# A change to a kernel

A Trainium2 kernel in Tile for eight cores. Each change is traced through the code before it is run; then its result is given, and at the end why.

## The inputs

From the reference program:

~~~python
kernel_name = 'mk_xattn_ffn_d2_seqx_r8_50ddb7'
~~~

The reference program's inputs, by name, type and shape, before any split over the cores:

~~~text
x: bfloat16 [16, 256, 128]
ctx_512: bfloat16 [16, 64, 64]
L0_xattn_Wk: bfloat16 [128, 128]
L0_xattn_bk: bfloat16 [128]
L0_xattn_Wq: bfloat16 [128, 128]
L0_xattn_bq: bfloat16 [128]
L0_xattn_Wv: bfloat16 [128, 128]
L0_xattn_bv: bfloat16 [128]
L0_xattn_Wck: bfloat16 [64, 128]
L0_xattn_bck: bfloat16 [128]
L0_xattn_Wcq: bfloat16 [128, 128]
L0_xattn_bcq: bfloat16 [128]
L0_xattn_Wcv: bfloat16 [64, 128]
L0_xattn_bcv: bfloat16 [128]
L0_xattn_Wp: bfloat16 [128, 128]
L0_xattn_bp: bfloat16 [128]
L0_ffn_Wr: bfloat16 [128, 8]
L0_ffn_br: bfloat16 [8]
L0_ffn_W1: bfloat16 [8, 128, 128]
L0_ffn_b1: bfloat16 [8, 128]
L0_ffn_W2: bfloat16 [8, 128, 128]
L0_ffn_b2: bfloat16 [8, 128]
L1_xattn_Wq: bfloat16 [128, 128]
L1_xattn_bq: bfloat16 [128]
L1_xattn_Wk: bfloat16 [64, 128]
L1_xattn_bk: bfloat16 [128]
L1_xattn_Wv: bfloat16 [64, 128]
L1_xattn_bv: bfloat16 [128]
L1_ffn_wr: bfloat16 [8, 128]
L1_ffn_w1: bfloat16 [8, 128, 512]
L1_ffn_b1: bfloat16 [8, 512]
L1_ffn_w2: bfloat16 [8, 512, 128]
L1_ffn_b2: bfloat16 [8, 128]
~~~

## The kernel

This version passes the check below. Parts that the changes do not touch are left out, as marked.

~~~python
import concourse.bass as bass
import concourse.tile as tile
from concourse import mybir
BF = mybir.dt.bfloat16
F32 = mybir.dt.float32
I32 = mybir.dt.int32
U32 = mybir.dt.uint32
ACT = mybir.ActivationFunctionType
ALU = mybir.AluOpType
AX = mybir.AxisListType
ENG = mybir.EngineType
SHARD = ("core_a", "core_b", "hbm")
GROUPS = [list(range(8))]
CAP = 1280.0
NWARM = 4
SC = float(1.0 / 8.0 ** 0.5)
def input_shard_spec():
    return {"x": (SHARD, None, None), "ctx_512": (SHARD, None, None)}
def kernel(tc, ins, outs):
    nc = tc.nc
    x, ctx = ins["x"], ins["ctx_512"]
    out = outs[0]
    pid = nc.partition_id()
    with (
        tc.tile_pool(name="const", bufs=1) as cp,
        tc.tile_pool(name="work", bufs=2) as wp,
        tc.tile_pool(name="prob", bufs=5) as pp,
        tc.tile_pool(name="hid", bufs=8) as hp_,
        tc.tile_pool(name="big", bufs=2, space=bass.MemoryType.PSUM) as pbig,
        tc.tile_pool(name="acc", bufs=1, space=bass.MemoryType.PSUM) as pacc,
        tc.tile_pool(name="misc", bufs=2, space=bass.MemoryType.PSUM) as pm,
        tc.manual_schedule(engines={ENG.Activation, ENG.Pool, ENG.SP, ENG.PE, ENG.DVE}),
    ):
        x_sb = cp.tile([128, 2, 2, 128], BF, name="x_sb")
        xv = x[:, :, :].rearrange("b (p t) d -> p b t d", t=2)
        def load(name, shape, src, eng):
            t = cp.tile(shape, BF, name=name)
            eng.dma_start(out=t[:], in_=src)
            return t
        def col(key, eng):
            return load("c_" + key, [128, 1], ins[key][:].unsqueeze(1), eng)
        def w0(key, eng, k=128):
            return load("w_" + key, [k, 128], ins["L0_xattn_" + key][:, :], eng)
        SP, AC, GP = nc.sync, nc.scalar, nc.gpsimd
        LNEXP = "natural_log_exp_and_others"
# ... lines 46 to 48 left out
        w["Wk"] = w0("Wk", AC)
        w["Wq"] = w0("Wq", SP)
        iot = cp.tile([128, 1], I32, name="iot")
        GP.iota(iot[:], pattern=[[0, 1]], base=0, channel_multiplier=1)
        bk = col("L0_xattn_bk", GP)
        ident = cp.tile([128, 128], BF, name="ident")
        GP.memset(ident[:], 0.0)
        GP.affine_select(out=ident[:], in_=ident[:], pattern=[[-1, 128]], compare_op=ALU.not_equal, fill=1.0, base=0, channel_multiplier=1)
        bq = col("L0_xattn_bq", GP)
        w["Wv"] = w0("Wv", SP)
        bvb = load("bvb", [128, 128], ins["L0_xattn_bv"][:].unsqueeze(0).to_broadcast([128, 128]), SP)
        ctx_sb = load("ctx_sb", [128, 64], ctx[:, :, :].rearrange("b k c -> (b k) c"), SP)
        w["Wck"] = w0("Wck", SP, 64)
        w["Wcq"] = w0("Wcq", SP)
        w["Wcv"] = w0("Wcv", SP, 64)
        bck = col("L0_xattn_bck", GP)
        bcq = col("L0_xattn_bcq", GP)
        bcvb = load("bcvb", [128, 128], ins["L0_xattn_bcv"][:].unsqueeze(0).to_broadcast([128, 128]), SP)
        w["Wp"] = w0("Wp", SP)
        bpb = load("bpb", [128, 128], ins["L0_xattn_bp"][:].unsqueeze(0).to_broadcast([128, 128]), SP)
        w1k = load("w1k", [64, 128], ins["L1_xattn_Wk"][:, :], SP)
        w1v = load("w1v", [64, 128], ins["L1_xattn_Wv"][:, :], SP)
        w1q = load("w1q", [128, 128], ins["L1_xattn_Wq"][:, :], SP)
        fWr = load("fWr", [128, 8], ins["L0_ffn_Wr"][:, :], SP)
        br_row = load("br_row", [1, 8], ins["L0_ffn_br"][:].unsqueeze(0), SP)
        fW1 = load("fW1", [128, 8, 128], ins["L0_ffn_W1"][:, :, :].rearrange("e d f -> d e f"), SP)
        fW2 = load("fW2", [128, 8, 128], ins["L0_ffn_W2"][:, :, :].rearrange("e f d -> f e d"), SP)
        wz = cp.tile([128, 512], BF, name="wz")
        nc.vector.memset(wz[:], 0.0)
        eps = cp.tile([128, 1], F32, name="eps")
        nc.vector.memset(eps[:], 1e-5)
        one1 = cp.tile([1, 1], F32, name="one1")
        nc.vector.memset(one1[:], 1.0)
        jm = cp.tile([128, 4], BF, name="jm")
        iof = cp.tile([128, 1], F32, name="iof")
        nc.vector.tensor_scalar(out=iot[:], in0=iot[:], scalar1=31, scalar2=None, op0=ALU.bitwise_and)
        nc.vector.tensor_scalar(out=iot[:], in0=iot[:], scalar1=3, scalar2=None, op0=ALU.arith_shift_right)
        nc.vector.tensor_copy(out=iof[:], in_=iot[:])
        for j in range(4):
            nc.vector.tensor_scalar(out=jm[:, j : j + 1], in0=iof[:], scalar1=float(j), scalar2=None, op0=ALU.is_equal)
        VS = []
        for b in range(2):
            t_ = cp.tile([128, 2, 16, 9], BF, name="VS%d" % b)
            nc.vector.memset(t_[:, :, :, 8:9], 1.0)
            VS.append(t_)
        VC = cp.tile([128, 2, 4, 2, 2, 9], BF, name="VC")
        GP.memset(VC[:], 0.0)
        for u in range(2):
            GP.memset(VC[64 * u : 64 * u + 64, :, :, :, u, 8:9], 1.0)
        h4s = []
        for b in range(2):
            t_ = cp.tile([128, 2, 128], BF, name="h4_%d" % b)
            nc.vector.memset(t_[:, :, 0:1], 1.0)
            h4s.append(t_)
        ones = cp.tile([128, 256], BF, name="ones")
        nc.vector.memset(ones[:], 1.0)
        def warm_in(dst, n):
            for i in range(n):
                nc.tensor.matmul(dst[:, i % 2, :], lhsT=wz[:, 0:128], rhs=wz[:], start=True, stop=True, skip_group_check=True)
        def evac(b, dst, src):
            if b == 0:
                nc.scalar.copy(dst, src)
            else:
                nc.vector.tensor_copy(out=dst, in_=src)
        def stats(src):
            st = wp.tile([128, 2, 6], F32, name="st")
            mv = wp.tile([128, 2, 2], F32, name="mv")
            for t in range(2):
                nc.vector.bn_stats(out=st[:, t, :], in_=src[:, t, :])
            for t in range(2):
                nc.vector.bn_aggr(out=mv[:, t, :], in_=st[:, t, :])
            return mv
        def rstd_(mv):
            lnv = wp.tile([128, 2], F32, name="lnv")
            rs = wp.tile([128, 2], F32, name="rstd")
            nc.scalar.activation(lnv[:], mv[:, :, 1], ACT.Ln, bias=eps[:])
            nc.scalar.activation(rs[:], lnv[:], ACT.Exp, scale=-0.5)
            return rs
        def normal1(h, src, mv, rs, t, lo=0):
            nc.vector.tensor_scalar(out=h[:, t, lo:], in0=src[:, t, lo:], scalar1=mv[:, t, 0:1], scalar2=rs[:, t : t + 1], op0=ALU.subtract, op1=ALU.mult)
        def normal(h, src, mv, rs, lo=0):
            for t in range(2):
                nc.vector.tensor_scalar(out=h[:, t, lo:], in0=src[:, t, lo:], scalar1=mv[:, t, 0:1], scalar2=rs[:, t : t + 1], op0=ALU.subtract, op1=ALU.mult)
        def transposes(h, mid=None):
            tp = pm.tile([128, 2, 128], BF, name="m")
            for t in range(2):
                if t == 1 and mid is not None:
                    mid()
                nc.tensor.transpose(tp[:, t, :], h[:, t, :], ident[:])
            return tp
        ctxT = cp.tile([64, 128], BF, name="ctxT")
        ctxD = cp.tile([64, 2, 2, 64], BF, name="ctxD")
        kcTm = cp.tile([128, 4, 128], BF, name="kcTm")
        def ctx_1():
            tp = pm.tile([128, 1024], BF, name="m")
            nc.tensor.transpose(tp[0:64, 0:128], ctx_sb[:], ident[:])
            nc.vector.tensor_copy(out=ctxT[:], in_=tp[0:64, 0:128])
            nc.vector.tensor_copy(out=ctxD[:], in_=ctxT[:].rearrange("c (b k) -> c b k", b=2).unsqueeze(2).to_broadcast([64, 2, 2, 64]))
        def ctx_2():
            mp = pm.tile([128, 512], F32, name="m")
            nc.tensor.matmul(mp[:, 0:128], lhsT=w["Wck"][:], rhs=ctxT[:], start=True, stop=True)
            kc = wp.tile([128, 128], BF, name="kc")
            nc.vector.tensor_scalar(out=kc[:], in0=mp[:, 0:128], scalar1=bck[:], scalar2=None, op0=ALU.add)
            for j in range(4):
                nc.vector.tensor_scalar(out=kcTm[:, j, :], in0=kc[:], scalar1=jm[:, j : j + 1], scalar2=None, op0=ALU.mult)
        def ctx_3():
            mp = pm.tile([128, 512], F32, name="m")
            for b in range(2):
                nc.tensor.matmul(mp[:, b * 128 : b * 128 + 128], lhsT=ctxD[:, b, :, :].rearrange("c u k -> c (u k)"), rhs=w["Wcv"][:], start=True, stop=True)
            for b in range(2):
                for u in range(2):
                    rr = slice(64 * u, 64 * u + 64)
                    nc.vector.tensor_tensor(
                        out=VC[rr, b, :, :, u, 0:8],
                        in0=mp[rr, b * 128 : b * 128 + 128].rearrange("p (g u j d) -> p g u j d", g=4, u=2, j=2)[:, :, u],
                        in1=bcvb[rr].rearrange("p (g u j d) -> p g u j d", g=4, u=2, j=2)[:, :, u],
                        op=ALU.add,
                    )
        def front_ln(b):
            xb = x_sb[:, b]
            mv = stats(xb)
            rs = rstd_(mv)
            h = wp.tile([128, 2, 128], BF, name="ha_")
            normal(h, xb, mv, rs)
            return h
        def front_t(b, h):
            tp = transposes(h)
            hT = wp.tile([128, 256], BF, name="hTa")
            nc.vector.tensor_copy(out=hT[:].rearrange("d (p t) -> d t p", t=2), in_=tp[:])
            return hT
        def front_kq(b, hT):
            mk = pm.tile([128, 512], F32, name="m")
            nc.tensor.matmul(mk[:, 0:256], lhsT=w["Wk"][:], rhs=hT[:], start=True, stop=True)
            mq = pm.tile([128, 512], F32, name="m")
            nc.tensor.matmul(mq[:, 0:256], lhsT=w["Wq"][:], rhs=hT[:], start=True, stop=True)
            kTm = wp.tile([128, 4, 256], BF, name="kTm")
            qT = wp.tile([128, 256], BF, name="qT")
            kT = wp.tile([128, 256], BF, name="kT")
            nc.vector.tensor_scalar(out=kT[:], in0=mk[:, 0:256], scalar1=bk[:], scalar2=None, op0=ALU.add)
            if b == 0:
                nc.scalar.activation(qT[:], mq[:, 0:256], ACT.Identity, bias=bq[:])
            else:
                nc.vector.tensor_scalar(out=qT[:], in0=mq[:, 0:256], scalar1=bq[:], scalar2=None, op0=ALU.add)
            for j in range(4):
                nc.vector.tensor_scalar(out=kTm[:, j, :], in0=kT[:], scalar1=jm[:, j : j + 1], scalar2=None, op0=ALU.mult)
            return kTm, qT
        def front_v(b, hT):
            mv_ = pm.tile([128, 512], F32, name="m")
            for t in range(2):
                nc.tensor.matmul(mv_[:, t * 128 : t * 128 + 128], lhsT=hT[:, t * 128 : t * 128 + 128], rhs=w["Wv"][:], start=True, stop=True)
            nc.vector.tensor_tensor(
                out=VS[b][:, :, :, 0:8],
                in0=mv_[:, 0:256].rearrange("p (t h d) -> p t h d", t=2, h=16),
                in1=bvb[:].rearrange("p (h d) -> p h d", h=16).unsqueeze(1).to_broadcast([128, 2, 16, 8]),
                op=ALU.add,
            )
        def front_qc(b, hT):
            mq = pm.tile([128, 512], F32, name="m")
            nc.tensor.matmul(mq[:, 0:256], lhsT=w["Wcq"][:], rhs=hT[:], start=True, stop=True)
            qcT = wp.tile([128, 256], BF, name="qcT")
            nc.vector.tensor_scalar(out=qcT[:], in0=mq[:, 0:256], scalar1=bcq[:], scalar2=None, op0=ALU.add)
            return qcT
        def rg(g):
            return slice(32 * g, 32 * g + 32)
        def scores(b, kind, gp, kTm, qT, qcT):
            s = pbig.tile([128, 2, 512], F32, name="s")
            p = pp.tile([128, 2, 512], BF, name="p")
            if kind[0] == "A":
                for ji in range(2):
                    for gi in range(2):
                        r = rg(2 * gp + gi)
                        nc.tensor.matmul(s[:, gi, ji * 256 : ji * 256 + 256], lhsT=kTm[r, 2 * kind[1] + ji, 0:128], rhs=qT[r, :], start=True, stop=True)
            elif kind[0] == "B":
                for j in range(4):
                    for gi in range(2):
                        r = rg(2 * gp + gi)
                        nc.tensor.matmul(s[:, gi, j * 128 : j * 128 + 128], lhsT=kTm[r, j, 128:256], rhs=qT[r, 128:256], start=True, stop=True)
            else:
                for ji in range(2):
                    for hf in range(2):
                        for gi in range(2):
                            r = rg(2 * gp + gi)
                            nc.tensor.matmul(s[64 * hf : 64 * hf + 64, gi, ji * 256 : ji * 256 + 256], lhsT=kcTm[r, 2 * hf + ji, b * 64 : b * 64 + 64], rhs=qcT[r, :], start=True, stop=True)
            nc.scalar.activation(p[:], s[:], ACT.Exp, scale=SC)
            if kind[0] == "A":
                m = p[:].rearrange("p g (j q) -> p g j q", q=256)[:, :, :, 0:128]
                nc.gpsimd.affine_select(out=m, in_=m, pattern=[[0, 2], [0, 2], [1, 128]], compare_op=ALU.is_ge, fill=0.0, base=0, channel_multiplier=-1)
            elif kind[0] == "B":
                m = p[:].rearrange("p g (j q) -> p g j q", q=128)
                nc.gpsimd.affine_select(out=m, in_=m, pattern=[[0, 2], [0, 4], [1, 128]], compare_op=ALU.is_ge, fill=0.0, base=0, channel_multiplier=-1)
            return p
        def pv(acc, b, kind, gp, p):
            aS = acc["S"][:, 0:288].rearrange("p (t h c) -> p t h c", t=2, c=9) if kind[0] != "C" else None
            aC = acc["C"][:, 0:288].rearrange("p (t g j c) -> p t g j c", t=2, g=4, j=2) if kind[0] == "C" else None
            for gi in range(2):
                g = 2 * gp + gi
                if kind[0] == "A":
                    for ji in range(2):
                        h = 4 * g + 2 * kind[1] + ji
                        for t in range(2):
                            nc.tensor.matmul(aS[:, t, h, :], lhsT=p[:, gi, ji * 256 + t * 128 : ji * 256 + t * 128 + 128], rhs=VS[b][:, 0, h, :], start=(kind[1] == 0 and gp == 0 and gi == 0 and ji == 0 and t == 0), stop=True, skip_group_check=True)
                elif kind[0] == "B":
                    for j in range(4):
                        h = 4 * g + j
                        nc.tensor.matmul(aS[:, 1, h, :], lhsT=p[:, gi, j * 128 : j * 128 + 128], rhs=VS[b][:, 1, h, :], start=False, stop=True, skip_group_check=True)
                else:
                    for ji in range(2):
                        for t in range(2):
                            nc.tensor.matmul(aC[:, t, g, ji, :], lhsT=p[:, gi, ji * 256 + t * 128 : ji * 256 + t * 128 + 128], rhs=VC[:, b, g, ji].rearrange("p u c -> p (u c)"), start=(gp == 0 and gi == 0 and ji == 0 and t == 0), stop=True, skip_group_check=True)
        def new_acc(which):
            return pacc.tile([128, 512], F32, name="acc" + which)
        ORDER = [[("A", 0), ("A", 1), ("C", 0), ("B", 0)], [("C", 0), ("A", 0), ("A", 1), ("B", 0)]]
        x4 = cp.tile([128, 2, 256], BF, name="x4")
        accm = cp.tile([128, 2, 2, 128], F32, name="accm")
        R_all = cp.tile([128, 2, 2, 32], F32, name="R_all")
        hT4 = cp.tile([128, 512], BF, name="hT4")
        def router0(b):
            aC = accs[b]["C"]
            R0 = wp.tile([1, 16], F32, name="R0")
            nc.vector.reciprocal(out=R0[:], in_=aC[0:1, 0:144].rearrange("p (n c) -> p n c", c=9)[:, :, 8])
            yc0 = wp.tile([1, 128], F32, name="yc0")
            for u in range(2):
                nc.vector.tensor_tensor(
                    out=yc0[:].rearrange("p (g u j d) -> p g u j d", g=4, u=2, j=2)[:, :, u],
                    in0=aC[0:1, 0:144].rearrange("p (g j u c) -> p g u j c", g=4, j=2, c=9)[:, :, u, :, 0:8],
                    in1=R0[:].rearrange("p (g j u) -> p g u j", j=2, u=2)[:, :, u].unsqueeze(3).to_broadcast([1, 4, 2, 8]),
                    op=ALU.mult,
                )
            y0 = wp.tile([1, 128], BF, name="y0")
            nc.vector.tensor_tensor(out=y0[:].rearrange("p (h d) -> p h d", d=8), in0=yc0[:].rearrange("p (h d) -> p h d", d=8), in1=VS[b][0:1, 0, :, 0:8], op=ALU.add)
            yield
            mr = pm.tile([128, 512], F32, name="m")
            nc.tensor.matmul(mr[:, 0:1], lhsT=y0[:], rhs=ones[0:1, 0:1], start=True, stop=True)
            y0T = wp.tile([128, 1], BF, name="y0T")
            nc.vector.tensor_copy(out=y0T[:], in_=mr[:, 0:1])
            yield
            mr = pm.tile([128, 512], F32, name="m")
            nc.tensor.matmul(mr[0:1, 0:128], lhsT=y0T[:], rhs=w["Wp"][:], start=True, stop=True)
            x10 = wp.tile([1, 128], F32, name="x10")
            nc.vector.tensor_add(out=x10[:], in0=mr[0:1, 0:128], in1=xr[0:1, b, 0, :])
            st0 = wp.tile([1, 6], F32, name="st0")
            mv0 = wp.tile([1, 2], F32, name="mv0")
            nc.vector.bn_stats(out=st0[:], in_=x10[:])
            nc.vector.bn_aggr(out=mv0[:], in_=st0[:])
            ln0 = wp.tile([1, 1], F32, name="ln0")
            rs0 = wp.tile([1, 1], F32, name="rs0")
            nc.scalar.activation(ln0[:], mv0[:, 1:2], ACT.Ln, bias=eps[0:1, :])
            nc.scalar.activation(rs0[:], ln0[:], ACT.Exp, scale=-0.5)
            xm0 = wp.tile([1, 128], F32, name="xm0")
            nc.vector.tensor_scalar(out=xm0[:], in0=x10[:], scalar1=mv0[:, 0:1], scalar2=None, op0=ALU.subtract)
            yield
            mr = pm.tile([128, 512], F32, name="m")
            nc.tensor.matmul(mr[:, 0:1], lhsT=xm0[:], rhs=one1[:], start=True, stop=True)
            xm0T = wp.tile([128, 1], F32, name="xm0T")
            nc.vector.tensor_copy(out=xm0T[:], in_=mr[:, 0:1])
            yield
            mr = pm.tile([128, 512], F32, name="m")
            nc.tensor.matmul(mr[0:1, 0:8], lhsT=xm0T[:], rhs=fWrf[:], start=True, stop=True)
            sc = wp.tile([1, 8], F32, name="sc")
            nc.vector.scalar_tensor_tensor(out=sc[:], in0=mr[0:1, 0:8], scalar=rs0[:], in1=brf[:], op0=ALU.mult, op1=ALU.add)
            m8 = wp.tile([1, 8], F32, name="m8")
            i8 = wp.tile([1, 8], U32, name="i8")
            nc.vector.max_with_indices(out_max=m8[:], out_indices=i8[:], in_=sc[:])
            chosen[b] = i8
            yield
        def chain_router(b):
            yield from router0(b)
            load_choice(b)
        chosen, evs = {}, {}
        def load_choice(b):
            evs[b] = [nc.tensor.value_load(chosen[b][0:1, k : k + 1], min_val=0, max_val=7) for k in range(2)]
        def chain(b, acc, mid=None):
            aS, aC = acc["S"], acc["C"]
            R = R_all[:, b]
            yS = wp.tile([128, 2, 128], BF, name="yS")
            yC = wp.tile([128, 2, 128], BF, name="yC")
            nc.vector.reciprocal(out=R[:, 1, :], in_=aC[:, 0:288].rearrange("p (n c) -> p n c", c=9)[:, :, 8])
            for u in range(2):
                nc.vector.tensor_tensor(
                    out=yC[:].rearrange("p t (g u j d) -> p (t g) u j d", g=4, u=2, j=2)[:, :, u],
                    in0=aC[:, 0:288].rearrange("p (n j u c) -> p n u j c", j=2, u=2, c=9)[:, :, u, :, 0:8],
                    in1=R[:, 1, :].rearrange("p (n j u) -> p n u j", j=2, u=2)[:, :, u].unsqueeze(3).to_broadcast([128, 8, 2, 8]),
                    op=ALU.mult,
                )
            yield
            nc.vector.reciprocal(out=R[:, 0, :], in_=aS[:, 0:288].rearrange("p (n c) -> p n c", c=9)[:, :, 8])
            nc.vector.tensor_tensor(out=yS[:].rearrange("p t (h d) -> p (t h) d", d=8), in0=aS[:, 0:288].rearrange("p (n c) -> p n c", c=9)[:, :, 0:8], in1=R[:, 0, :].unsqueeze(2).to_broadcast([128, 32, 8]), op=ALU.mult)
            y = wp.tile([128, 2, 128], BF, name="y")
            nc.vector.tensor_tensor(out=y[:], in0=yS[:], in1=yC[:], op=ALU.add)
            yield
            tp = transposes(y)
            yT = wp.tile([128, 256], BF, name="yT")
            nc.vector.tensor_copy(out=yT[:], in_=tp[:].rearrange("d t p -> d (t p)"))
            yield
            mp = pm.tile([128, 2, 128], F32, name="m")
            for t in range(2):
                nc.tensor.matmul(mp[:, t, :], lhsT=yT[:, t::2], rhs=w["Wp"][:], start=True, stop=True)
            x1 = wp.tile([128, 2, 128], F32, name="x1")
# ... lines 347 to 352 left out
            h = wp.tile([128, 2, 128], BF, name="hf")
# ... lines 354 to 356 left out
            hT = wp.tile([128, 256], BF, name="hTf")
# ... lines 358 to 360 left out
            fs = pbig.tile([128, 2, 512], F32, name="s")
            hp = fs[:, 0, :].rearrange("p (k q) -> p k q", k=2)
            ga = wp.tile([128, 2, 256], BF, name="ga")
# ... lines 364 to 378 left out
            x2 = wp.tile([128, 2, 128], F32, name="x2")
# ... lines 380 to 383 left out
            h = wp.tile([128, 2, 128], BF, name="hc")
# ... lines 385 to 387 left out
            hT = wp.tile([128, 256], BF, name="hTc")
            evac(b, hT[:], tp[:].rearrange("d t p -> d (t p)"))
            yield
            sp = pm.tile([128, 2, 64], F32, name="m")
# ... lines 392 to 394 left out
            nm = wp.tile([128, 2], F32, name="nm")
            nc.vector.tensor_reduce(out=nm[:], in_=sp[:], axis=AX.X, op=ALU.max, negate=True)
            p = wp.tile([128, 2, 64], BF, name="p1")
            L = wp.tile([128, 2], F32, name="L1")
# ... lines 399 to 401 left out
            R1 = wp.tile([128, 2], F32, name="R1")
            nc.vector.reciprocal(out=R1[:], in_=L[:])
            tp = pm.tile([128, 1024], BF, name="m")
            for t in range(2):
                nc.tensor.transpose(tp[0:64, t * 128 : t * 128 + 128], p[:, t, :], ident[:])
            pT = wp.tile([64, 256], BF, name="pT")
            evac(b, pT[:], tp[0:64, 0:256])
            yield
            mp = pm.tile([128, 512], F32, name="m")
# ... lines 411 to 413 left out
            for t in range(2):
                nc.vector.scalar_tensor_tensor(out=x3[:, t, :], in0=mp[:, t * 128 : t * 128 + 128], scalar=R1[:, t : t + 1], in1=x2[:, t, :], op0=ALU.mult, op1=ALU.add)
            mv = stats(x3)
            yield
# ... lines 418 to 423 left out
            nc.vector.tensor_copy(out=hT4[:, b * 256 : b * 256 + 256], in_=tp[:].rearrange("d t p -> d (t p)"))
            yield "end"
        def safe_attention(b, kTm, qT, qcT):
            acc = {"S": new_acc("S"), "C": new_acc("C")}
            for gp in range(2):
                pA = [pp.tile([128, 2, 512], BF, name="p") for _ in range(2)]
                pB = pp.tile([128, 2, 512], BF, name="p")
                pC = pp.tile([128, 2, 512], BF, name="p")
                for gi in range(2):
                    r = rg(2 * gp + gi)
                    for j in range(4):
                        jp, ji = j // 2, j % 2
                        s = pm.tile([128, 2, 256], F32, name="m")
                        for t in range(2):
                            nc.tensor.matmul(s[:, t, :], lhsT=qT[r, t * 128 : t * 128 + 128], rhs=kTm[r, j, :], start=True, stop=True)
                        sb = wp.tile([128, 2, 256], F32, name="sb")
                        nc.scalar.activation(sb[:], s[:], ACT.Copy, scale=SC)
                        nc.gpsimd.affine_select(out=sb[:], in_=sb[:], pattern=[[128, 2], [-1, 256]], compare_op=ALU.is_ge, fill=-1e30, base=0, channel_multiplier=1)
                        nm = wp.tile([128, 2], F32, name="nmS")
                        nc.vector.tensor_reduce(out=nm[:], in_=sb[:], axis=AX.X, op=ALU.max, negate=True)
                        e = wp.tile([128, 2, 256], BF, name="eS")
                        for t in range(2):
                            nc.scalar.activation(e[:, t, :], sb[:, t, :], ACT.Exp, bias=nm[:, t : t + 1])
                        tp = pm.tile([128, 1024], BF, name="m")
                        for i, (t, k) in enumerate(((0, 0), (1, 0), (1, 1))):
                            nc.tensor.transpose(tp[:, i * 128 : i * 128 + 128], e[:, t, k * 128 : k * 128 + 128], ident[:])
                        nc.vector.tensor_copy(out=pA[jp][:, gi, ji * 256 : ji * 256 + 256], in_=tp[:, 0:256])
                        nc.vector.tensor_copy(out=pB[:, gi, j * 128 : j * 128 + 128], in_=tp[:, 256:384])
                        hf, jj = j // 2, j % 2
                        s = pm.tile([128, 2, 64], F32, name="m")
                        for t in range(2):
                            nc.tensor.matmul(s[:, t, :], lhsT=qcT[r, t * 128 : t * 128 + 128], rhs=kcTm[r, j, b * 64 : b * 64 + 64], start=True, stop=True)
                        sc_ = wp.tile([128, 2, 64], F32, name="sbC")
                        nc.scalar.activation(sc_[:], s[:], ACT.Copy, scale=SC)
                        nm = wp.tile([128, 2], F32, name="nmC")
                        nc.vector.tensor_reduce(out=nm[:], in_=sc_[:], axis=AX.X, op=ALU.max, negate=True)
                        e = wp.tile([128, 2, 64], BF, name="eC")
                        for t in range(2):
                            nc.scalar.activation(e[:, t, :], sc_[:, t, :], ACT.Exp, bias=nm[:, t : t + 1])
                        tp = pm.tile([128, 1024], BF, name="m")
                        hs = slice(64 * hf, 64 * hf + 64)
                        for t in range(2):
                            nc.tensor.transpose(tp[hs, t * 128 : t * 128 + 128], e[:, t, :], ident[:])
                        nc.vector.tensor_copy(out=pC[hs, gi, jj * 256 : jj * 256 + 256], in_=tp[hs, 0:256])
                for kind, p in ((("A", 0), pA[0]), (("A", 1), pA[1]), (("B", 0), pB), (("C", 0), pC)):
                    pv(acc, b, kind, gp, p)
            return acc
        xr = cp.tile([128, 2, 2, 128], F32, name="xr")
        fWrf = cp.tile([128, 8], F32, name="fWrf")
        brf = cp.tile([1, 8], F32, name="brf")
        fb1z = cp.tile([128, 1024], BF, name="fb1z")
        fb2z = cp.tile([128, 1024], BF, name="fb2z")
        k1T = cp.tile([128, 128], BF, name="k1T")
        v1 = cp.tile([64, 2, 128], BF, name="v1")
        w1qT = cp.tile([128, 128], BF, name="w1qT")
        M1 = cp.tile([128, 128], BF, name="M1")
        crow = cp.tile([128, 128], BF, name="crow")
        nc.vector.memset(crow[:], 0.0)
        mw1 = cp.tile([128, 8, 512], BF, name="mw1")
        mw1b = cp.tile([128, 8, 512], BF, name="mw1b")
        mw2 = cp.tile([128, 8, 4, 128], BF, name="mw2")
        wr2 = cp.tile([128, 16], BF, name="wr2")
        tri = cp.tile([128, 128], BF, name="tri")
        io8 = cp.tile([128, 8], F32, name="io8")
        rmask = cp.tile([128, 8, 8], F32, name="rmask")
# ... lines 489 to 505 left out
        def late_x():
            for b in range(2):
                GP.tensor_tensor(out=xr[:, b], in0=x_sb[:, b], in1=bpb[:].unsqueeze(1).to_broadcast([128, 2, 128]), op=ALU.add)
            nc.vector.tensor_copy(out=fWrf[:], in_=fWr[:])
            nc.vector.tensor_copy(out=brf[:], in_=br_row[:])
        def late_l1a():
            mp = pm.tile([128, 512], F32, name="m")
            nc.tensor.matmul(mp[:, 0:128], lhsT=w1k[:], rhs=ctxT[:], start=True, stop=True)
            nc.vector.tensor_scalar(out=k1T[:], in0=mp[:, 0:128], scalar1=b1k[:], scalar2=None, op0=ALU.add)
            tp = pm.tile([128, 1024], BF, name="m")
            nc.tensor.transpose(tp[:, 0:128], w1q[:], ident[:])
            nc.vector.tensor_copy(out=w1qT[:], in_=tp[:, 0:128])
        def late_l1b():
            mp = pm.tile([128, 512], F32, name="m")
            for b in range(2):
                nc.tensor.matmul(mp[0:64, b * 128 : b * 128 + 128], lhsT=ctxT[:, b * 64 : b * 64 + 64], rhs=w1v[:], start=True, stop=True)
            nc.vector.tensor_tensor(out=v1[:], in0=mp[0:64, 0:256].rearrange("p (b d) -> p b d", b=2), in1=bv1b[:].unsqueeze(1).to_broadcast([64, 2, 128]), op=ALU.add)
        def late_l1c():
            lt = pbig.tile([128, 2, 512], F32, name="s")
            nc.tensor.matmul(lt[:, 0, 0:128], lhsT=w1qT[:], rhs=k1T[:], start=True, stop=True)
            nc.tensor.matmul(lt[0:1, 0, 128:256], lhsT=b1q[:], rhs=k1T[:], start=True, stop=True)
            nc.tensor.matmul(lt[:, 1, 0:8], lhsT=mwr[:, :], rhs=ident[0:8, 0:8], start=True, stop=True)
            return lt
        def late_l1d(lt):
            nc.scalar.copy(M1[:], lt[:, 0, 0:128])
            nc.scalar.copy(crow[0:1, :], lt[0:1, 0, 128:256])
        def late_router(lt):
            wrd = wp.tile([128, 8], F32, name="wrd")
            nc.vector.tensor_tensor(out=wrd[:], in0=lt[:, 1, 0:8], in1=mwrb[:], op=ALU.subtract)
            nc.vector.tensor_copy(out=wr2[:, 0:8], in_=wrd[:])
            nc.vector.tensor_tensor(out=wr2[:, 8:16], in0=wrd[:], in1=wr2[:, 0:8], op=ALU.subtract)
        def late_w1(e):
            GP.tensor_tensor(out=mw1[:, e, :], in0=mw1[:, e, :], in1=mw1b[:, e, :], op=ALU.subtract)
        def late_pool():
            GP.memset(tri[:], 1.0)
            GP.affine_select(out=tri[:], in_=tri[:], pattern=[[1, 128]], compare_op=ALU.is_gt, fill=0.0, base=0, channel_multiplier=-1)
            GP.iota(io8[:], pattern=[[1, 8]], base=0, channel_multiplier=0, allow_small_or_imprecise_dtypes=True)
            GP.memset(rmask[:], 1.0)
            GP.affine_select(out=rmask[:], in_=rmask[:], pattern=[[1, 8], [-1, 8]], compare_op=ALU.is_gt, fill=0.0, base=0, channel_multiplier=0)
        fr = [{}, {}]
        def do_t(b):
            fr[b]["hT"] = front_t(b, fr[b]["h"])
        def do_kq(b):
            fr[b]["kTm"], fr[b]["qT"] = front_kq(b, fr[b]["hT"])
        def do_qc(b):
            fr[b]["qcT"] = front_qc(b, fr[b]["hT"])
        wt = pbig.tile([128, 2, 512], F32, name="s")
# ... lines 553 to 560 left out
        accs, gens = [None, None], [None, None]
        mids = {1: lambda: warm_small()}
        r0 = [None, None]
        def start_chain(b):
            gens[b] = chain(b, accs[b], mids.get(b))
            next(gens[b])
        def start_r0(b):
            r0[b] = router0(b)
            next(r0[b])
        def step(b):
            return lambda: next(gens[b])
        def rstep(b):
            return lambda: next(r0[b])
# ... lines 574 to 589 left out
        LP = 2
        chunks = [(b, kind, gp) for b in range(2) for kind in ORDER[b] for gp in range(2)]
        ps = []
        n_ch = len(chunks)
        accs = [{}, {}]
        for i in range(n_ch + 1 + LP):
            if i < n_ch:
                b, kind, gp = chunks[i]
                ps.append(scores(b, kind, gp, fr[b]["kTm"], fr[b]["qT"], fr[b].get("qcT")))
            k = i - 1
            if k < 0:
# ... lines 601 to 604 left out
            if 0 <= j < n_ch:
                b, kind, gp = chunks[j]
                which = "C" if kind[0] == "C" else "S"
                if which not in accs[b]:
                    accs[b][which] = new_acc(which)
                pv(accs[b], b, kind, gp, ps[j])
        next(gens[1])
        Rf = R_all[:].rearrange("p b s n -> p (b s n)")
        okl = cp.tile([128, 128], F32, name="okl")
        okb = cp.tile([128, 128], BF, name="okb")
        GP.tensor_scalar(out=okl[:], in0=Rf, scalar1=1e-25, scalar2=None, op0=ALU.is_ge)
        GP.tensor_scalar(out=okb[:], in0=Rf, scalar1=1e25, scalar2=None, op0=ALU.is_le)
        GP.tensor_tensor(out=okb[:], in0=okb[:], in1=okl[:], op=ALU.mult)
        mine = cp.tile([128, 9], F32, name="mine")
        def count_ok():
            fp = pm.tile([128, 512], F32, name="m")
            nc.tensor.matmul(fp[:, 0:128], lhsT=ones[:, 0:128], rhs=okb[:], start=True, stop=True)
            nc.vector.tensor_reduce(out=mine[:, 8:9], in_=fp[:, 0:128], axis=AX.X, op=ALU.add)
        load_choice(0)
        next(r0[1])
        next(gens[1])
        next(r0[1])
        late_pool()
        for e in range(8):
            late_w1(e)
        SP.dma_start(out=mw1[0:1, :, :], in_=ins["L1_ffn_b1"][:, :].unsqueeze(0))
        late_l1a()
        next(gens[1])
# ... lines 633 to 658 left out
        wt2 = pbig.tile([128, 2, 512], F32, name="s")
        def warm_small():
            nc.tensor.matmul(wt2[:, 0, 0:256], lhsT=wz[:, 0:128], rhs=wz[:, 0:256], start=True, stop=True, skip_group_check=True)
# ... lines 662 to 671 left out
        NE = 8
        units = [(b, e) for b in range(2) for e in range(NE)]
        has, kept = {}, {}
        def once(shape, dt, name):
            if name not in kept:
                kept[name] = cp.tile(shape, dt, name=name)
            return kept[name]
        def w1_unit(u):
            b, e = units[u]
            s = pbig.tile([128, 4, 256], F32, name="s")
            ha = hp_.tile([128, 4, 256], BF, name="ha")
            for c in range(4):
                nc.tensor.matmul(s[:, c, :], lhsT=mw1[:, e, c * 128 : c * 128 + 128], rhs=hT4[:, b * 256 : b * 256 + 256], start=True, stop=True)
            nc.scalar.activation(ha[:], s[:], ACT.Gelu_apprx_tanh)
            has[u] = ha
        yps = {}
        def bank(i, shape):
            return pacc.tile(shape, F32, name="accS" if i == 0 else "accC") if i < 2 else pm.tile(shape, F32, name="m")
# ... lines 690 to 702 left out
        def evac_unit(u):
            b, e = units[u]
            yp = yps.pop(u)
            for t in range(2):
                o = x4[:, b, t * 128 : t * 128 + 128] if e == NE - 1 else accm[:, b, t, :]
                nc.vector.scalar_tensor_tensor(out=o, in0=yp[:, t, :], scalar=kept["gt"][:, 2 * b + t, e : e + 1], in1=accm[:, b, t, :], op0=ALU.mult, op1=ALU.add)
        bad = []
        def moe(tag):
            w1_unit(0)
            lg = pm.tile([128, 4, 8], F32, name="m")
# ... lines 713 to 727 left out
            cnt_p = pm.tile([128, 6, 8], F32, name="m")
# ... lines 729 to 731 left out
            allc = cp.tile([128, 8, 9], F32, name="allc" + tag)
# ... lines 733 to 752 left out
            g1_ = once([128, 4], F32, "g1")
            nc.vector.tensor_scalar(out=g0_[:], in0=th[:], scalar1=0.5, scalar2=0.5, op0=ALU.mult, op1=ALU.add)
            nc.vector.tensor_scalar(out=g1_[:], in0=th[:], scalar1=-0.5, scalar2=0.5, op0=ALU.mult, op1=ALU.add)
            gt = once([128, 4, 8], F32, "gt")
            gt1 = once([128, 4, 8], F32, "gt1")
            nc.vector.tensor_tensor(out=gt[:], in0=oh[0][:], in1=g0_[:].unsqueeze(2).to_broadcast([128, 4, 8]), op=ALU.mult)
            nc.vector.tensor_tensor(out=gt1[:], in0=oh[1][:], in1=g1_[:].unsqueeze(2).to_broadcast([128, 4, 8]), op=ALU.mult)
            nc.vector.tensor_add(out=gt[:], in0=gt[:], in1=gt1[:])
            am = once([128, 8, 8], F32, "am")
            nc.vector.tensor_tensor(out=am[:], in0=allc[:, :, 0:8], in1=rmask[:].rearrange("p r q -> p (r q)")[:, bass.ds(pid * 8, 8)].unsqueeze(2).to_broadcast([128, 8, 8]), op=ALU.mult)
            base = once([128, 8], F32, "base")
            nc.vector.tensor_reduce(out=base[:], in_=am[:].rearrange("p r e -> p e r"), axis=AX.X, op=ALU.add)
            posf = pos[:].rearrange("p b t e -> p (b t) e")
            nc.vector.tensor_tensor(out=posf, in0=posf, in1=base[:].unsqueeze(1).to_broadcast([128, 4, 8]), op=ALU.add)
            nc.vector.scalar_tensor_tensor(out=gt[:], in0=posf, scalar=CAP, in1=gt[:], op0=ALU.is_lt, op1=ALU.mult)
            gtb = once([128, 4, 8], BF, "gtb")
            nc.vector.tensor_copy(out=gtb[:], in_=gt[:])
            def set_flag():
                nok = once([1, 1], F32, "nok")
                flag = once([1, 1], I32, "flag")
                nc.vector.tensor_reduce(out=nok[:], in_=allc[0:1, :, 8], axis=AX.X, op=ALU.add)
                nc.vector.tensor_scalar(out=flag[:], in0=nok[:], scalar1=8 * 128.0 * 128.0 - 0.5, scalar2=None, op0=ALU.is_lt)
            ov = out[:, :, :].rearrange("(r b) (p t) d -> p b r (t d)", r=8, t=2)
            def gather(b):
                every = cp.tile([128, 8, 256], BF, name="every%d" % b + tag)
                with tc.collective(replica_groups=GROUPS, shared_outs=[every[:]], sems=1) as cc:
                    (rv,) = cc.sems
                    inc = cc.remote_dma_broadcast_einops(every[:], x4[:, b, :], remote_sem=rv, repeat="R p f -> S p R f")
                    cc.wait_inc(rv, inc, acquire=[every[:]])
                for q in range(2):
                    SP.dma_start(out=ov[:, b, 4 * q : 4 * q + 4], in_=every[:, 4 * q : 4 * q + 4, :])
            gT = once([8, 512], BF, "gT")
            def b2_t():
                tp = pacc.tile([128, 1024], BF, name="accS")
                for t in range(4):
                    nc.tensor.transpose(tp[0:8, t * 128 : t * 128 + 128], gtb[:, t, :], ident[:])
                nc.scalar.copy(gT[:], tp[0:8, 0:512])
            def b2_add():
                mp = pacc.tile([128, 4, 128], F32, name="accS")
                for t in range(4):
                    nc.tensor.matmul(mp[:, t, :], lhsT=gT[:, t * 128 : t * 128 + 128], rhs=b2sb[:], start=True, stop=True)
                am_ = accm[:].rearrange("p b t d -> p (b t d)")
                nc.vector.tensor_tensor(out=am_, in0=mp[:].rearrange("p t d -> p (t d)"), in1=am_, op=ALU.add)
            n = len(units)
            leave = {5: [0, 1], 6: [2, 3], 7: [4, 5], 8: [6, 7], 9: [8], 10: [9, 10]}
            for k in range(1, n):
# ... lines 799 to 805 left out
                for u in leave.get(k, [k] if k > 10 else []):
                    evac_unit(u)
                    if u == NE - 1:
                        gather(0)
                if k == 9 and tag == "":
                    set_flag()
            if tag == "":
                bad.append(nc.values_load(kept["flag"][0:1, 0:1], min_val=0, max_val=1))
            gather(1)
        moe("")
        with tc.If(bad[0] > 0):
            nc.scalar.preload_act_table_set(LNEXP)
            for b in range(2):
                accs[b] = safe_attention(b, fr[b]["kTm"], fr[b]["qT"], fr[b]["qcT"])
                for g in (chain_router(b), chain(b, accs[b])):
                    for _ in g:
                        pass
            moe("s")
~~~

## The check

Each version is built for the chip and then run in the instruction-level simulator with its race detector on. The run must end, and the outputs must be finite and agree with the reference within bounds. A version can fail by a data race, a semaphore race, a deadlock, NaN or inf, wrong values, a read of memory that it has not written, or a refusal by the build. The simulator fills memory that was never written with NaN and refuses most reads of bytes that still belong to an earlier tile. Tile gives a tile its slot at its first write; tiles of one tag take their slots in the order in which the code first writes them, while other ready work may be reordered; a deadlock over slots is found when the kernel is built. The race detector takes semaphore waits and drains, with what follows from them, as order. Queue order serves between TensorE's matmuls and transposes, except in the row-tile case below; on another engine it does not order a compute instruction's write after an earlier compute instruction's read, whatever the distance. It also counts as data races, when nothing orders them, two engines on one PSUM bank and 32-partition quadrant, reads included; two matmuls from different row tiles of one tiling mode into one bank and quadrant; and two Pool instructions in which different Q7 cores both read or both write the same 16 partitions, the cores being counted from each operand's start partition. A wait on an engine's compute instruction covers its earlier compute instructions. Most reads of SBUF or PSUM bytes last written under another tensor's name are refused, padding included.

## Change 1, to the kernel above

~~~diff
--- before.py
+++ after.py
@@ -14,6 +14,9 @@
 CAP = 1280.0
 NWARM = 4
 SC = float(1.0 / 8.0 ** 0.5)
+CL = 7.0
+SH = 60.0
+TINY = 1e-36
 def input_shard_spec():
     return {"x": (SHARD, None, None), "ctx_512": (SHARD, None, None)}
 def kernel(tc, ins, outs):
@@ -54,7 +57,7 @@
         ident = cp.tile([128, 128], BF, name="ident")
         GP.memset(ident[:], 0.0)
         GP.affine_select(out=ident[:], in_=ident[:], pattern=[[-1, 128]], compare_op=ALU.not_equal, fill=1.0, base=0, channel_multiplier=1)
-        bq = col("L0_xattn_bq", GP)
+        bq = load("bq", [1, 128], ins["L0_xattn_bq"][:].unsqueeze(0), GP)
         w["Wv"] = w0("Wv", SP)
         bvb = load("bvb", [128, 128], ins["L0_xattn_bv"][:].unsqueeze(0).to_broadcast([128, 128]), SP)
         ctx_sb = load("ctx_sb", [128, 64], ctx[:, :, :].rearrange("b k c -> (b k) c"), SP)
@@ -62,7 +65,7 @@
         w["Wcq"] = w0("Wcq", SP)
         w["Wcv"] = w0("Wcv", SP, 64)
         bck = col("L0_xattn_bck", GP)
-        bcq = col("L0_xattn_bcq", GP)
+        bcq = load("bcq", [1, 128], ins["L0_xattn_bcq"][:].unsqueeze(0), GP)
         bcvb = load("bcvb", [128, 128], ins["L0_xattn_bcv"][:].unsqueeze(0).to_broadcast([128, 128]), SP)
         w["Wp"] = w0("Wp", SP)
         bpb = load("bpb", [128, 128], ins["L0_xattn_bp"][:].unsqueeze(0).to_broadcast([128, 128]), SP)
@@ -79,13 +82,19 @@
         nc.vector.memset(eps[:], 1e-5)
         one1 = cp.tile([1, 1], F32, name="one1")
         nc.vector.memset(one1[:], 1.0)
-        jm = cp.tile([128, 4], BF, name="jm")
+        shift = cp.tile([128, 1], F32, name="shift")
+        nc.vector.memset(shift[:], -SH)
+        jhi = cp.tile([128, 4], F32, name="jhi")
+        jlo = cp.tile([128, 4], F32, name="jlo")
+        qone = cp.tile([1, 256], BF, name="qone")
+        nc.vector.memset(qone[:], 1.0)
         iof = cp.tile([128, 1], F32, name="iof")
         nc.vector.tensor_scalar(out=iot[:], in0=iot[:], scalar1=31, scalar2=None, op0=ALU.bitwise_and)
         nc.vector.tensor_scalar(out=iot[:], in0=iot[:], scalar1=3, scalar2=None, op0=ALU.arith_shift_right)
         nc.vector.tensor_copy(out=iof[:], in_=iot[:])
         for j in range(4):
-            nc.vector.tensor_scalar(out=jm[:, j : j + 1], in0=iof[:], scalar1=float(j), scalar2=None, op0=ALU.is_equal)
+            nc.vector.tensor_scalar(out=jhi[:, j : j + 1], in0=iof[:], scalar1=float(j), scalar2=CL, op0=ALU.is_equal, op1=ALU.mult)
+        nc.vector.tensor_scalar(out=jlo[:], in0=jhi[:], scalar1=-1.0, scalar2=None, op0=ALU.mult)
         VS = []
         for b in range(2):
             t_ = cp.tile([128, 2, 16, 9], BF, name="VS%d" % b)
@@ -144,13 +153,19 @@
             nc.tensor.transpose(tp[0:64, 0:128], ctx_sb[:], ident[:])
             nc.vector.tensor_copy(out=ctxT[:], in_=tp[0:64, 0:128])
             nc.vector.tensor_copy(out=ctxD[:], in_=ctxT[:].rearrange("c (b k) -> c b k", b=2).unsqueeze(2).to_broadcast([64, 2, 2, 64]))
-        def ctx_2():
+        def heads(dst, src, bounds):
+            for j in range(4):
+                nc.vector.tensor_scalar(out=dst[:, j, :], in0=src[:], scalar1=bounds[0][:, j : j + 1], scalar2=bounds[1][:, j : j + 1], op0=ALU.max, op1=ALU.min)
+        def clamp_q(dst, src, c):
+            nc.vector.tensor_scalar(out=dst, in0=src, scalar1=-c, scalar2=c, op0=ALU.max, op1=ALU.min)
+        checked = []
+        def ctx_2(bounds=(jlo, jhi)):
             mp = pm.tile([128, 512], F32, name="m")
             nc.tensor.matmul(mp[:, 0:128], lhsT=w["Wck"][:], rhs=ctxT[:], start=True, stop=True)
             kc = wp.tile([128, 128], BF, name="kc")
             nc.vector.tensor_scalar(out=kc[:], in0=mp[:, 0:128], scalar1=bck[:], scalar2=None, op0=ALU.add)
-            for j in range(4):
-                nc.vector.tensor_scalar(out=kcTm[:, j, :], in0=kc[:], scalar1=jm[:, j : j + 1], scalar2=None, op0=ALU.mult)
+            heads(kcTm, kc, bounds)
+            checked.append(kc)
         def ctx_3():
             mp = pm.tile([128, 512], F32, name="m")
             for b in range(2):
@@ -176,21 +191,22 @@
             hT = wp.tile([128, 256], BF, name="hTa")
             nc.vector.tensor_copy(out=hT[:].rearrange("d (p t) -> d t p", t=2), in_=tp[:])
             return hT
-        def front_kq(b, hT):
+        def front_kq(b, hT, bounds=(jlo, jhi), c=CL):
             mk = pm.tile([128, 512], F32, name="m")
             nc.tensor.matmul(mk[:, 0:256], lhsT=w["Wk"][:], rhs=hT[:], start=True, stop=True)
             mq = pm.tile([128, 512], F32, name="m")
-            nc.tensor.matmul(mq[:, 0:256], lhsT=w["Wq"][:], rhs=hT[:], start=True, stop=True)
+            nc.tensor.matmul(mq[:, 0:256], lhsT=bq[:], rhs=qone[:], start=True, stop=False)
+            nc.tensor.matmul(mq[:, 0:256], lhsT=w["Wq"][:], rhs=hT[:], start=False, stop=True)
             kTm = wp.tile([128, 4, 256], BF, name="kTm")
             qT = wp.tile([128, 256], BF, name="qT")
             kT = wp.tile([128, 256], BF, name="kT")
-            nc.vector.tensor_scalar(out=kT[:], in0=mk[:, 0:256], scalar1=bk[:], scalar2=None, op0=ALU.add)
             if b == 0:
-                nc.scalar.activation(qT[:], mq[:, 0:256], ACT.Identity, bias=bq[:])
+                nc.scalar.activation(kT[:], mk[:, 0:256], ACT.Identity, bias=bk[:])
             else:
-                nc.vector.tensor_scalar(out=qT[:], in0=mq[:, 0:256], scalar1=bq[:], scalar2=None, op0=ALU.add)
-            for j in range(4):
-                nc.vector.tensor_scalar(out=kTm[:, j, :], in0=kT[:], scalar1=jm[:, j : j + 1], scalar2=None, op0=ALU.mult)
+                nc.vector.tensor_scalar(out=kT[:], in0=mk[:, 0:256], scalar1=bk[:], scalar2=None, op0=ALU.add)
+            clamp_q(qT[:], mq[:, 0:256], c)
+            heads(kTm, kT, bounds)
+            checked.extend([kT, qT])
             return kTm, qT
         def front_v(b, hT):
             mv_ = pm.tile([128, 512], F32, name="m")
@@ -202,11 +218,13 @@
                 in1=bvb[:].rearrange("p (h d) -> p h d", h=16).unsqueeze(1).to_broadcast([128, 2, 16, 8]),
                 op=ALU.add,
             )
-        def front_qc(b, hT):
+        def front_qc(b, hT, c=CL):
             mq = pm.tile([128, 512], F32, name="m")
-            nc.tensor.matmul(mq[:, 0:256], lhsT=w["Wcq"][:], rhs=hT[:], start=True, stop=True)
+            nc.tensor.matmul(mq[:, 0:256], lhsT=bcq[:], rhs=qone[:], start=True, stop=False)
+            nc.tensor.matmul(mq[:, 0:256], lhsT=w["Wcq"][:], rhs=hT[:], start=False, stop=True)
             qcT = wp.tile([128, 256], BF, name="qcT")
-            nc.vector.tensor_scalar(out=qcT[:], in0=mq[:, 0:256], scalar1=bcq[:], scalar2=None, op0=ALU.add)
+            clamp_q(qcT[:], mq[:, 0:256], c)
+            checked.append(qcT)
             return qcT
         def rg(g):
             return slice(32 * g, 32 * g + 32)
@@ -229,7 +247,7 @@
                         for gi in range(2):
                             r = rg(2 * gp + gi)
                             nc.tensor.matmul(s[64 * hf : 64 * hf + 64, gi, ji * 256 : ji * 256 + 256], lhsT=kcTm[r, 2 * hf + ji, b * 64 : b * 64 + 64], rhs=qcT[r, :], start=True, stop=True)
-            nc.scalar.activation(p[:], s[:], ACT.Exp, scale=SC)
+            nc.scalar.activation(p[:], s[:], ACT.Exp, scale=SC, bias=shift[:])
             if kind[0] == "A":
                 m = p[:].rearrange("p g (j q) -> p g j q", q=256)[:, :, :, 0:128]
                 nc.gpsimd.affine_select(out=m, in_=m, pattern=[[0, 2], [0, 2], [1, 128]], compare_op=ALU.is_ge, fill=0.0, base=0, channel_multiplier=-1)
@@ -262,10 +280,12 @@
         accm = cp.tile([128, 2, 2, 128], F32, name="accm")
         R_all = cp.tile([128, 2, 2, 32], F32, name="R_all")
         hT4 = cp.tile([128, 512], BF, name="hT4")
+        def recip(dst, src):
+            nc.vector.tensor_scalar(out=dst, in0=src, scalar1=TINY, scalar2=-1.0, op0=ALU.max, op1=ALU.pow)
         def router0(b):
             aC = accs[b]["C"]
             R0 = wp.tile([1, 16], F32, name="R0")
-            nc.vector.reciprocal(out=R0[:], in_=aC[0:1, 0:144].rearrange("p (n c) -> p n c", c=9)[:, :, 8])
+            recip(R0[:], aC[0:1, 0:144].rearrange("p (n c) -> p n c", c=9)[:, :, 8])
             yc0 = wp.tile([1, 128], F32, name="yc0")
             for u in range(2):
                 nc.vector.tensor_tensor(
@@ -322,7 +342,7 @@
             R = R_all[:, b]
             yS = wp.tile([128, 2, 128], BF, name="yS")
             yC = wp.tile([128, 2, 128], BF, name="yC")
-            nc.vector.reciprocal(out=R[:, 1, :], in_=aC[:, 0:288].rearrange("p (n c) -> p n c", c=9)[:, :, 8])
+            recip(R[:, 1, :], aC[:, 0:288].rearrange("p (n c) -> p n c", c=9)[:, :, 8])
             for u in range(2):
                 nc.vector.tensor_tensor(
                     out=yC[:].rearrange("p t (g u j d) -> p (t g) u j d", g=4, u=2, j=2)[:, :, u],
@@ -331,7 +351,7 @@
                     op=ALU.mult,
                 )
             yield
-            nc.vector.reciprocal(out=R[:, 0, :], in_=aS[:, 0:288].rearrange("p (n c) -> p n c", c=9)[:, :, 8])
+            recip(R[:, 0, :], aS[:, 0:288].rearrange("p (n c) -> p n c", c=9)[:, :, 8])
             nc.vector.tensor_tensor(out=yS[:].rearrange("p t (h d) -> p (t h) d", d=8), in0=aS[:, 0:288].rearrange("p (n c) -> p n c", c=9)[:, :, 0:8], in1=R[:, 0, :].unsqueeze(2).to_broadcast([128, 32, 8]), op=ALU.mult)
             y = wp.tile([128, 2, 128], BF, name="y")
             nc.vector.tensor_tensor(out=y[:], in0=yS[:], in1=yC[:], op=ALU.add)
@@ -610,16 +630,19 @@
                 pv(accs[b], b, kind, gp, ps[j])
         next(gens[1])
         Rf = R_all[:].rearrange("p b s n -> p (b s n)")
-        okl = cp.tile([128, 128], F32, name="okl")
-        okb = cp.tile([128, 128], BF, name="okb")
-        GP.tensor_scalar(out=okl[:], in0=Rf, scalar1=1e-25, scalar2=None, op0=ALU.is_ge)
-        GP.tensor_scalar(out=okb[:], in0=Rf, scalar1=1e25, scalar2=None, op0=ALU.is_le)
-        GP.tensor_tensor(out=okb[:], in0=okb[:], in1=okl[:], op=ALU.mult)
+        okb = cp.tile([128, 384], BF, name="okb")
+        inr = cp.tile([128, 256], BF, name="inr")
+        GP.tensor_scalar(out=okb[:, 0:128], in0=Rf, scalar1=1e33, scalar2=None, op0=ALU.is_le)
+        GP.memset(okb[:, 128:384], 1.0)
+        for t_ in checked:
+            n_ = t_.shape[1]
+            GP.tensor_scalar(out=inr[:, 0:n_], in0=t_[:], scalar1=0.0, scalar2=CL, op0=ALU.abs_max, op1=ALU.is_lt)
+            GP.tensor_tensor(out=okb[:, 128 : 128 + n_], in0=okb[:, 128 : 128 + n_], in1=inr[:, 0:n_], op=ALU.mult)
         mine = cp.tile([128, 9], F32, name="mine")
         def count_ok():
             fp = pm.tile([128, 512], F32, name="m")
-            nc.tensor.matmul(fp[:, 0:128], lhsT=ones[:, 0:128], rhs=okb[:], start=True, stop=True)
-            nc.vector.tensor_reduce(out=mine[:, 8:9], in_=fp[:, 0:128], axis=AX.X, op=ALU.add)
+            nc.tensor.matmul(fp[:, 0:384], lhsT=ones[:, 0:128], rhs=okb[:], start=True, stop=True)
+            nc.vector.tensor_reduce(out=mine[:, 8:9], in_=fp[:, 0:384], axis=AX.X, op=ALU.add)
         load_choice(0)
         next(r0[1])
         next(gens[1])
@@ -771,7 +794,7 @@
                 nok = once([1, 1], F32, "nok")
                 flag = once([1, 1], I32, "flag")
                 nc.vector.tensor_reduce(out=nok[:], in_=allc[0:1, :, 8], axis=AX.X, op=ALU.add)
-                nc.vector.tensor_scalar(out=flag[:], in0=nok[:], scalar1=8 * 128.0 * 128.0 - 0.5, scalar2=None, op0=ALU.is_lt)
+                nc.vector.tensor_scalar(out=flag[:], in0=nok[:], scalar1=8 * 128.0 * 384.0 - 0.5, scalar2=None, op0=ALU.is_lt)
             ov = out[:, :, :].rearrange("(r b) (p t) d -> p b r (t d)", r=8, t=2)
             def gather(b):
                 every = cp.tile([128, 8, 256], BF, name="every%d" % b + tag)
@@ -815,8 +838,14 @@
         moe("")
         with tc.If(bad[0] > 0):
             nc.scalar.preload_act_table_set(LNEXP)
+            whi = cp.tile([128, 4], F32, name="whi")
+            wlo = cp.tile([128, 4], F32, name="wlo")
+            nc.vector.tensor_scalar(out=whi[:], in0=jhi[:], scalar1=1e30, scalar2=None, op0=ALU.mult)
+            nc.vector.tensor_scalar(out=wlo[:], in0=jhi[:], scalar1=-1e30, scalar2=None, op0=ALU.mult)
+            ctx_2((wlo, whi))
             for b in range(2):
-                accs[b] = safe_attention(b, fr[b]["kTm"], fr[b]["qT"], fr[b]["qcT"])
+                kTm, qT = front_kq(b, fr[b]["hT"], (wlo, whi), 1e30)
+                accs[b] = safe_attention(b, kTm, qT, front_qc(b, fr[b]["hT"], 1e30))
                 for g in (chain_router(b), chain(b, accs[b])):
                     for _ in g:
                         pass
~~~

### Trace

**Step 1. The hunks in order.**
- Constants `CL`, `SH` and `TINY` are added.
- `bq` and `bcq` change from `[128,1]` columns to `[1,128]` rows, still loaded on the Pool queue.
- `jm` goes. New `cp` tiles are `shift` [128,1], `jhi` and `jlo` [128,4] F32, and `qone` [1,256] BF.
- `heads`, `clamp_q` and the list `checked` are new. `ctx_2` takes bounds and registers `kc`.
- `front_kq` adds the q bias by a K=1 matmul, clamps `qT`, and moves `kT` for b=0 to ScalarE.
- `front_qc` gets the same bias matmul and clamp.
- The Exp in `scores` takes `bias=shift[:]`.
- `recip` replaces three reciprocals by max and pow.
- `okb` grows to [128,384], `inr` [128,256] is added and `okl` goes. The count matmul and the flag threshold follow.
- The `tc.If` block recomputes `kcTm`, `kTm`, `qT` and `qcT` with wide bounds.

**Step 2. Head masks.** `jhi` is `(iof == j) * 7.0`, so it holds 7 on the eight partitions of head j in each group of 32 and 0 elsewhere. `jlo` is its negative. `max(src, jlo)` then `min(…, jhi)` gives a clamp to ±7 inside the head and zero outside, which is what the multiplication by `jm` gave for values within ±7. For j=0, partitions 0–7 pass and 8–31 give zero. For j=3, partitions 24–31 pass. Both pointer scalars are F32, and the Trainium skill's VectorE page requires two `[P,1]` scalars to share a dtype. All four columns of `jhi` are written before `jlo` reads them, on tracked tiles.

**Step 3. Bias by matmul.** Does `lhsT=bq[:]` with `rhs=qone[:]` have the right shape? Contraction is 1, M is 128 and N is 256, so `mq[:, 0:256]` receives bq[m] in every column. It has `start=True`, and the next matmul into the same 256 columns has `start=False`, so the bits are set on all of them and it accumulates. The output is 1 KiB in one bank. Could this count as two row tiles of one tiling mode? The first operand starts at partition 0 with K=1 and the second at partition 0 with K=128. Both begin at row 0, so they are not distinct row tiles of one mode, and queue order serves. `qone` is memset over all 256 elements, and the DMAs fill all of `bq` and `bcq`.

**Step 4. `kT` on ScalarE for b=0.** `nc.scalar.activation(kT[:], mk[:, 0:256], ACT.Identity, bias=bk[:])` reads the bank of `mk` while VectorE clamps from the bank of `mq`. Two live PSUM tiles never share a bank, so no collision arises. `heads(kTm, kT, …)` is a tracked read on VectorE, and Tile supplies its wait. `bk` is still a column and is loaded earlier on the Pool queue than the `bq` on which this ScalarE slot previously waited. The order of first writes within each tag is unchanged: `m` still goes to `mk`, then `mq`.

**Step 5. Range of the shifted exponent.** The largest score is 8·7·7 = 392, times 0.3536 about 138.6. After −60 it is 78.6, and exp of that is about 1.4e34. A sum of 256 such terms is about 3.5e36, below 3.4e38. Multiplying by V could exceed the limit only for |v| near 100. At an ordinary score near 0, exp(−60) is 8.8e-27, a normal bf16 number. Causal row 0 has one key, so its denominator is about 1e-26 and its reciprocal about 1e26, below 1e33. Does `TINY` change normal rows? 1e-36 lies far below them. A zero sum gives R = 1e36, finite, and is flagged by `1e33`. The product of numerator and R returns to order one, and the normalisation removes the shift. `shift[:]` is a whole [128,1] column memset near the start and is a legal bias operand.

**Step 6. `recip`.** VectorE reads one PSUM tensor and takes two immediates: max, then pow with −1. The base is at least 1e-36, so neither division by zero nor a negative base arises. Destinations `R0` and `R_all` are F32. The Trainium skill does not say anything about pow; no line shows it refused.

**Step 7. The count.** What does `checked` hold at the loop? It holds `kc` (128 columns) and, for each b, `kT`, `qT` and `qcT` (256 each): seven tiles, with at most two per `wp` tag of `bufs=2`. So no slot wait or deadlock arises over them, provided no omitted line makes another. A trip for one 256-wide tile writes `inr[:, 0:256]` and then multiplies `okb[:, 128:384]`. The `kc` trip uses 128 columns, so no stale part of `inr` is read. `okb` is fully written: 0:128 from Rf, where 2·2·32 = 128, and 128:384 by memset. Pool reuses `inr` as write, read, write, all from partition 0, so each core keeps its own 16 partitions, and tracked dependencies supply the waits. All operands are SBUF, so Pool may read them. `abs_max` with 0 gives |x|.

**Step 8. Threshold.** `fp[:, 0:384]` is 1536 bytes, within a bank. Each column sums to 128, giving 49152 per core and 393216 over eight. The constant is `8*128*384 - 0.5` = 393215.5, exact in fp32. A good run leaves the flag 0. A value rounding to 7.0 fails `is_lt` and only sends the run to the fallback.

**Step 9. The fallback.** `whi` is 7e30 or 0 and `wlo` its negative, both finite. `ctx_2((wlo, whi))` rewrites `kcTm` after the last normal readers. `front_kq` takes fresh `kTm`, `qT` and `kT` slots whose old tiles are read only by `heads`, `scores` and the Pool checks, all earlier in the code. `fr[b]["hT"]` has tag `hTa`, two tiles in two slots, with no printed third allocation. Is an old `fr[b]["kTm"]` still read afterwards? The call now passes the new `kTm` and `qT`. Softmax there subtracts the row maximum, so it does not use `shift`. Its denominators are at least 1, so `recip` agrees with the old reciprocal.

**Step 10. Leftovers.** Lines 553 to 560 and 574 to 589 are left out, as are parts of `chain` and `moe`. A use of `jm`, `bq` or `okl` there cannot be seen. The printed uses were all converted. SBUF growth is about 2 KiB per partition, so no space question arises.

**Step 11. Weighing.** No fault survives. The riskiest new access is the late Pool read of the `wp` tiles in `checked`. It closes on `bufs=2` with two tiles per tag before the `If`. Next come pow and abs_max as operators, against which no printed line speaks. The forecast is that the version passes.

Verdict before the run: it passes the check (chance of passing: 80 in 100).

### Result

The version was refused by the build.

~~~text
AssertionError: tensor_scalar on nc.gpsimd: op0=abs_max and op1=is_lt must each be one of bypass, add, subtract, mult, max, min, is_equal, is_gt, is_ge, is_le, is_lt, the Pool engine's TENSOR_SCALAR op set (neuron-cc: NCC_IXCG966 "Instruction engine check failed (Pool)"; a bit-vector op pair is a Vector-engine-only form there, NCC_IBIR766). not_equal and the bit-vector ops run on nc.vector.tensor_scalar; divide, pow, mod and abs_max on neither engine's tensor_scalar
~~~

## Trying a fix

The message refuses `op0=abs_max` with `op1=is_lt` in a `tensor_scalar` on `nc.gpsimd`. The only printed call with that pair is the added `GP.tensor_scalar(out=inr[:, 0:n_], …)` in the loop over `checked`. `is_lt` is in the listed Pool set; `abs_max` is not, and the message says VectorE's `tensor_scalar` lacks it too, so moving the call would not help. The repair must test both sides of CL with listed operators: x < 7 and x > -7, each multiplied into `okb`. The same sentence excludes `pow` on either engine, and the change put `op1=ALU.pow` into `recip`. That is the same slip at a second place. There the floor TINY stays as a `max`, followed by the `reciprocal` that the kernel used before.

~~~diff
--- before.py
+++ after.py
@@ -282,5 +282,6 @@
         hT4 = cp.tile([128, 512], BF, name="hT4")
         def recip(dst, src):
-            nc.vector.tensor_scalar(out=dst, in0=src, scalar1=TINY, scalar2=-1.0, op0=ALU.max, op1=ALU.pow)
+            nc.vector.tensor_scalar(out=dst, in0=src, scalar1=TINY, scalar2=None, op0=ALU.max)
+            nc.vector.reciprocal(out=dst, in_=dst)
         def router0(b):
             aC = accs[b]["C"]
@@ -637,6 +638,7 @@
         for t_ in checked:
             n_ = t_.shape[1]
-            GP.tensor_scalar(out=inr[:, 0:n_], in0=t_[:], scalar1=0.0, scalar2=CL, op0=ALU.abs_max, op1=ALU.is_lt)
-            GP.tensor_tensor(out=okb[:, 128 : 128 + n_], in0=okb[:, 128 : 128 + n_], in1=inr[:, 0:n_], op=ALU.mult)
+            for lim, cmp_ in ((CL, ALU.is_lt), (-CL, ALU.is_gt)):
+                GP.tensor_scalar(out=inr[:, 0:n_], in0=t_[:], scalar1=lim, scalar2=None, op0=cmp_)
+                GP.tensor_tensor(out=okb[:, 128 : 128 + n_], in0=okb[:, 128 : 128 + n_], in1=inr[:, 0:n_], op=ALU.mult)
         mine = cp.tile([128, 9], F32, name="mine")
         def count_ok():
~~~

All operators left in the two places are named as allowed or were already in the kernel. The in-place `reciprocal` names the same elements as source and destination, and Tile orders it after the `max`. The extra Pool pairs all start at partition 0, and the count stays at 393216. No tile is added. What may still show is a fault that the refusal hid: a left-out use of `jm`, or the values after the shift of 60. Chance of passing: 77 in 100.

The patched version passed the check.

The run confirms that the patched version passes the check; it was not run on a chip. The patch cures the fault: the range test still covers both bounds, -7 and 7, and the floor TINY stays, so no part of the change is given up. It costs two more Pool instructions per tile and one more VectorE instruction per `recip`. No run tested the `recip` hunk alone, so its necessity is not proven. No further printed place needs mending.

## Why change 1 failed

The rule comes from the message: each op of a Pool `tensor_scalar` must be in a listed set. Before the change these lines were safe because the Pool checks used only `is_ge`, `is_le` and `mult`. Shapes, memory and order play no part, and the first trip of the loop is enough.

By the same message `pow` is in neither engine's `tensor_scalar`. The `recip` in `chain` after its first yield was nevertheless traced before the loop, by the printed `next(gens[1])`, without this assertion. Whether a later check would have refused it was not run.

On a chip. The build refuses this version, so no program exists and nothing reaches a chip.

The trace in hindsight. Step 7 stopped short: "All operands are SBUF, so Pool may read them. `abs_max` with 0 gives |x|." It checked memory and arithmetic and assumed that the op was allowed on the Pool engine. The printed code offered a signal: `abs_max` was new to that engine.

Step 6 also reasoned badly. It closed `pow` on "no line shows it refused", the absence of a rule, although the three passing lines it replaced used `nc.vector.reciprocal`. The message puts `pow` outside VectorE's `tensor_scalar`. Step 11's "No fault survives" is therefore false: it named both ops only as next in line and ranked a slot question above them.

The recounted numbers stand: seven tiles in `checked`, 393216 against 393215.5, and about 1.4e34 for the largest exponential.

To carry over. When a change brings an ALU op that the engine's tensor_scalar does not use elsewhere in the kernel, here `abs_max` on Pool and `pow` on VectorE, check that op against that engine's op set, apart from memory, dtype and arithmetic.
